# A change to a kernel

A Trainium2 kernel in raw Bass. Each change is traced through the code before it is run; then its result is given, and at the end why.

## The inputs

The reference program's inputs, by name, type and shape:

~~~text
L0_attn_x: float32 [8, 1024, 128]
L0_attn_w_wave: float32 [128, 24]
L0_attn_b_wave: float32 [24]
L0_attn_w_query: float32 [128, 128]
L0_attn_b_query: float32 [128]
L0_attn_key_weight: float32 [16]
L0_attn_w_se1: float32 [128, 32]
L0_attn_b_se1: float32 [32]
L0_attn_w_se2: float32 [32, 128]
L0_attn_b_se2: float32 [128]
L0_attn_w_out: float32 [128, 128]
L0_ffn_shared_w1: float32 [512, 128]
L0_ffn_shared_w2: float32 [128, 512]
L0_ffn_experts_w1: float32 [8, 512, 128]
L0_ffn_experts_w2: float32 [8, 128, 512]
L0_ffn_gate_w: float32 [8, 128]
~~~

## The kernel

This version passes the check below. Parts that the changes do not touch are left out, as marked.

~~~python
from contextlib import ExitStack
import concourse.bass as bass
from concourse import mybir
def build_program(nc, x, w_wave, b_wave, w_query, b_query, key_weight, w_se1, b_se1, w_se2, b_se2,
                  w_out, shared_w1, shared_w2, experts_w1, experts_w2, gate_w, out):
    F32, F32R, BF16 = mybir.dt.float32, mybir.dt.float32r, mybir.dt.bfloat16
    U32 = mybir.dt.uint32
    ALU = mybir.AluOpType
    ACT = mybir.ActivationFunctionType
    AX = mybir.AxisListType.X
    P = 128
    B, L, C = x.shape
    NT = L // P
    NH = w_wave.shape[1] // 3
    D = C // NH
    NW, NQ = w_wave.shape[1], w_query.shape[1]
    NP = NW + NQ
    MAXK = 16
    NK = MAXK + 1
    NE = experts_w1.shape[0]
    HID = experts_w1.shape[1]
    NHC = HID // P
    HALF = L // 2
    EPS = 1e-5
    LOW, HIGH = 264, 336
    MAGIC = float(3 * 2 ** 22)
    NU = 2 * (NE + 1)
    HB = P // 2
    NJ = L // HB
    def window(j):
        first, end = j * HB - LOW, j * HB + HIGH
        if first < 0:
            return 0, 0, 0, -(-end // P)
        if end > L:
            c = first // P
            return 0, c, c * P, NT - c
        copy = 1 if first % P == SHIFTS[1] else 2
        return copy, first // P, first, -(-(end - first) // P)
    SHIFTS = (0, (-LOW) % P, (HB - LOW) % P)
    SLOTS = [(j, i) for j in range(NJ) for i in range(window(j)[3])]
    SLOTS_BEFORE = [sum(window(k)[3] for k in range(j)) for j in range(NJ + 1)]
    NS = len(SLOTS)
    WMAX = P * max(window(j)[3] for j in range(NJ))
    MISS = -256.0
    UNITS_AFTER = (2, 2, 2, 2, 2, 2, 2, 1)
    NX, NWT = 2, 3
    ctx = ExitStack()
    with ctx:
        def sb(name, shape, dt=F32):
            return ctx.enter_context(nc.sbuf_tensor(name, shape, dt))
        def sem(name):
            return ctx.enter_context(nc.semaphore(name))
        ident = sb("ident", [P, P])
        ident_bf = sb("ident_bf", [P, P], BF16)
        rows = sb("rows", [P, L])
        half_ident = sb("half_ident", [P, HB])
# ... lines 57 to 65 left out
        se1_w = sb("se1_w", [P, C // 4])
# ... lines 67 to 70 left out
        gate_raw = sb("gate_raw", [NE, C])
        gate_wT = sb("gate_wT", [P, NE])
# ... lines 73 to 78 left out
        xnT = sb("xnT", [P, L])
# ... lines 80 to 95 left out
        slope_parts = sb("slope_parts", [P, 2, NT * NH], F32R)
# ... lines 97 to 115 left out
        slope_diag = sb("slope_diag", [P, 2, NH, HB], F32R)
# ... lines 117 to 135 left out
        se_tanh, se_lin = shared[0:C // 4, 0:L], shared[0:C // 4, L:2 * L]
        se_gate, out_tanh, attn = shared[:, 2 * L:3 * L], shared[:, 3 * L:4 * L], shared[:, 4 * L:5 * L]
        xn2 = shared[:, 5 * L:6 * L].rearrange("p (t c) -> p t c", t=NT)
        xn2T = shared[:, 6 * L:7 * L]
        next_xT = shared[:, 8 * L:9 * L]
        rdenom_wide = shared[:, 7 * L:8 * L].rearrange("p (n d) -> p n d", d=D)
        bank = [ctx.enter_context(nc.psum_tensor(f"bank{i}", [P, 512], F32)) for i in range(8)]
        turn = bank[0:NX]
        ahead_ps = bank[2]
        mixed = bank[3:5]
        misc = bank[4]
        up = bank[5:7]
        down = bank[7]
        NGW = 2 * (NE + 1)
        NG = 5 * NT
        NR = 2 * NT + NT * NH
        MAX_AT = 2 * NG + 2 * NR
        names = ("setup_consts setup_act setup_dve raw_loaded_even raw_loaded_odd small_loaded gate_turned "
                 "weights_turned weights_hi weights_free "
                 "x_loaded res_loaded var2_ready rstd2_ready var_ready rstd_ready xn_ready x_ready rows_moved xn_turned xnT_ready "
                 "proj_done proj_ready tanh_ready silu_ready wave_ready geometry geometry_twice "
                 "geometry_out params params_twice params_out max_ready max_rows_even max_rows_odd sums_ready "
                 "sums_exp sums_masked wide_ready candidates window_ready slopes_ready "
                 "first_candidates first_windows first_rows "
                 "exponents weights_ready mixed_slot gathered "
                 "rdenom_turned mix_ready se1_done se1_tanh se1_ready se2_done se2_tanh "
                 "gated out_done out_tanh_ready x1_ready xn2_ready xn2_turned xn2T_ready hi_ready lo_ready "
                 "logits_done logits_read gap_ready gap_tanh up_done silu_done down_done acc_done stored "
                 "dve_seq pool_seq").split()
        s = {n: sem(n) for n in names}
# ... lines 166 to 170 left out
            def __init__(self, eng, sem):
                self.eng, self.sem, self.n = eng, sem, 0
            def __call__(self, ins):
                self.n += 1
                ins.then_inc(self.sem, 1)
            def wait(self):
                self.eng.wait_ge(self.sem, self.n)
        def clear_semaphores():
            with nc.Block(no_gpsimd_drain=True) as block:
                @block.sync
                def _(sp):
                    for n in names[0::5]:
                        sp.sem_clear(s[n])
                @block.gpsimd
                def _(pool):
                    for n in names[1::5]:
                        pool.sem_clear(s[n])
                @block.scalar
                def _(act):
                    for n in names[2::5]:
                        act.sem_clear(s[n])
                @block.vector
                def _(dve):
                    for n in names[3::5]:
                        dve.sem_clear(s[n])
                @block.tensor
                def _(pe):
                    for n in names[4::5]:
                        pe.sem_clear(s[n])
        def setup():
            with nc.Block() as block:
                @block.sync
                def _(sp):
                    sp.dma_start(x_in[:], x_dram[:, 0:NT, :]).then_inc(s["x_loaded"], 16)
                    sp.wait_ge(s["x_loaded"], 16)
                @block.gpsimd
                def _(pool):
                    seq = Chain(pool, s["pool_seq"])
                    nc.gpsimd.memset(ident[:], 0.0)
                    seq(nc.gpsimd.memset(ident_bf[:], 0.0))
                    seq.wait()
                    for m in (ident, ident_bf):
                        nc.gpsimd.affine_select(out=m[:], in_=m[:], compare_op=ALU.not_equal, fill=1.0,
                                                base=0, pattern=[[-1, P]], channel_multiplier=1)
                    nc.gpsimd.memset(minus_half[:], -0.5)
                    iota = dict(allow_small_or_imprecise_dtypes=True)
                    nc.gpsimd.iota(rows[:], [[1, L]], base=0, channel_multiplier=0, **iota)
                    nc.gpsimd.iota(centers, [[P, NT]], base=0, channel_multiplier=1, **iota)
                    nc.gpsimd.iota(strides[:, 0:NK], [[1, NK]], base=0, channel_multiplier=0, **iota)
                    nc.gpsimd.iota(strides[:, NK:], [[-1, MAXK]], base=-1, channel_multiplier=0, **iota)
                    nc.gpsimd.iota(falling[:], [[-1, NK]], base=MAXK, channel_multiplier=0, **iota)
                    nc.gpsimd.iota(expert_ids[:], [[1, NE]], base=0, channel_multiplier=0,
                                   **iota).then_inc(s["setup_consts"], 1)
                @block.scalar
                def _(act):
                    small = [(w_proj[:, 0:NW], w_wave), (w_proj[:, NW:NP], w_query),
                             (bias_proj[:, 0:NW], b_wave.partition_broadcast(P)),
                             (bias_proj[:, NW:NP], b_query.partition_broadcast(P)),
                             (key_w[:, 0, :], key_weight.partition_broadcast(P)),
                             (se1_w[:], w_se1), (se2_w[:], w_se2),
                             (se1_b[:, 0:1], b_se1.rearrange("(p a) -> p a", a=1)),
                             (se2_b[:, 0:1], b_se2.rearrange("(p a) -> p a", a=1)),
                             (out_w[:], w_out), (gate_raw[:], gate_w)]
                    for dst, src in small:
                        act.dma_start(dst, src).then_inc(s["small_loaded"], 16)
                    act.wait_ge(s["gate_turned"], 1)
                    nc.scalar.activation(gate_wT[:], misc[:, 0:NE], ACT.Copy)
                @block.tensor
                def _(pe):
                    pe.wait_ge(s["setup_consts"], 1)
                    pe.wait_ge(s["small_loaded"], 16 * 11)
                    nc.tensor.transpose(misc[:, 0:NE], gate_raw[:], ident[0:NE, 0:NE]
                                        ).then_inc(s["gate_turned"], 1)
                @block.vector
                def _(dve):
                    dve.wait_ge(s["setup_consts"], 1)
                    for hf in range(2):
                        for i in range(2):
                            nc.vector.tensor_copy(pick[:, hf, i * HB:(i + 1) * HB], ident[:, hf * HB:(hf + 1) * HB])
                    nc.vector.tensor_tensor(half_ident[:], ident[:, 0:HB], ident[:, HB:P], ALU.add)
                    nc.vector.tensor_reduce(stats[:, 0, 0:2, 0:4], ident[:].rearrange(
                        "p (g q d) -> p q g d", q=2, d=D), AX, ALU.add).then_inc(s["dve_seq"], 1)
                    dve.wait_ge(s["dve_seq"], 1)
                    nc.vector.tensor_reduce(parity[:], stats[:, 0, 0:2, 0:4], AX, ALU.add)
                    for r in range(2):
                        for h in range(NH):
                            for i in range(2):
                                nc.vector.tensor_scalar(miss_diag[0:HB, r, h, i * HB:(i + 1) * HB],
                                                        ident[0:HB, 0:HB], MISS, None, ALU.mult)
                    for k in range(2):
                        nc.vector.tensor_scalar(miss[HB:HB + 2, k, :], rows[HB:HB + 2, 0:WMAX], 0.0, 1.0,
                                                ALU.mult, ALU.add)
                    dve.wait_ge(s["small_loaded"], 16 * 11)
                    for h in range(1, NH):
                        nc.vector.tensor_copy(key_w[:, h, :], key_w[:, 0, :])
                    nc.vector.tensor_scalar(se1_b[:, 1:2], se1_b[:, 0:1], 0.5, None, ALU.mult)
                    nc.vector.tensor_scalar(se2_b[:, 1:2], se2_b[:, 0:1], 0.5, None, ALU.mult)
                    nc.vector.tensor_scalar(out_w[:], out_w[:], 0.5, None, ALU.mult)
        def step(b, attention, ffn, ahead):
# ... lines 270 to 272 left out
            def ffn_units(n):
                for _ in range(n):
                    plan.extend(units.pop(0) if units else [])
            def begin(n):
                plan.extend([("exponent", n), ("exp", n)])
# ... lines 278 to 292 left out
            if attention:
                begun = 0
                for t in range(NT):
                    for n in range(SLOTS_BEFORE[2 * t], SLOTS_BEFORE[2 * t + 2]):
                        if n >= begun:
                            begin(n)
                            begun = n + 1
                        if n - NX >= SLOTS_BEFORE[2 * t]:
                            plan.append(("product", n - NX))
                        j, i = SLOTS[n]
                        if i == window(j)[3] - 1:
                            plan += behind[j]
                    last = SLOTS_BEFORE[2 * t + 2] - 1
                    count = UNITS_AFTER[t]
                    unit = units.pop(0) if units and count else []
                    plan += unit[0:1] + [("product", last - 1)] + unit[1:2] + [("product", last)]
                    if count > 1:
                        plan += unit[NHC:] + unit[2:NHC]
                        ffn_units(count - 2)
                        unit = units.pop(0) if units else []
                        plan += unit[0:NHC]
                    else:
                        plan += unit[2:NHC]
                    plan.append(("gather", t))
                    if t + 1 < NT:
                        for n in range(last + 1, last + 1 + NX):
                            begin(n)
                            begun = n + 1
                    plan += unit[NHC:]
                for k in range(5):
                    plan.append(("post", k))
                    if k < 4:
                        ffn_units(1)
# ... lines 326 to 337 left out
            def expert_of(m):
                return m // (NE + 1), (m - 1) % (NE + 1) if m % (NE + 1) else NE
            with nc.Block(no_gpsimd_drain=True) as block:
                @block.sync
                def _(sp):
                    def load_max_rows(t, done):
                        for part in range(2):
                            sp.dma_start(miss_diag[HB + part:HB + part + 1, t % 2].bitcast(F32),
                                         max_parts[t * NH:(t + 1) * NH, part, :].bitcast(F32)).then_inc(done, 16)
                    def store(hf):
                        sp.dma_start(out_dram[:, bass.ds((b - 1) * NT + hf * NT // 2, NT // 2), :],
                                     acc[:, hf * NT // 2:(hf + 1) * NT // 2]).then_inc(s["stored"], 16)
                    if attention:
                        sp.dma_start(x_res[:], x_dram[:, bass.ds(b * NT, NT), :]).then_inc(s["res_loaded"], 16)
                        for a in range(2):
                            r = SHIFTS[a + 1]
                            sp.dma_start(moved[0:P - r, a], xn[r:P, 0:NT - 1]).then_inc(s["rows_moved"], 16)
                            sp.dma_start(moved[P - r:P, a], xn[0:r, 1:NT]).then_inc(s["rows_moved"], 16)
                        if ahead:
                            sp.dma_start(x_in[:], x_dram[:, bass.ds((b + 1) % B * NT, NT), :]
                                         ).then_inc(s["x_loaded"], 16)
                        for t in range(2, NT):
                            sp.wait_ge(s["exponents"], SLOTS_BEFORE[2 * t - 2])
                            load_max_rows(t, max_rows[t % 2])
                    if ffn:
                        sp.wait_ge(s["acc_done"], NE + 1)
                        store(0)
                    if ahead:
                        sp.wait_ge(s["max_ready"], 1)
                        for t in range(2):
                            load_max_rows(t, s["first_rows"])
                    if ffn:
                        sp.wait_ge(s["acc_done"], 2 * (NE + 1))
                        store(1)
                        sp.wait_ge(s["stored"], 32)
                    if attention:
                        sp.wait_ge(max_rows[0], 16 * (NT - 2))
                        sp.wait_ge(max_rows[1], 16 * (NT - 2))
                        sp.wait_ge(s["rows_moved"], 64)
                        sp.wait_ge(s["res_loaded"], 16)
                    if ahead:
                        sp.wait_ge(s["first_rows"], 64)
                        if attention:
                            sp.wait_ge(s["x_loaded"], 16)
                @block.gpsimd
                def _(pool):
                    seq = Chain(pool, s["pool_seq"])
                    def reciprocal_root(a):
                        pool.wait_ge(s[("var_ready", "var2_ready")[a]], 1)
                        nc.gpsimd.tensor_tensor(rstd[:, a], var_eps[:, a], minus_half[:, a], ALU.pow
                                                ).then_inc(s[("rstd_ready", "rstd2_ready")[a]], 1)
                    def base(j, first=False):
                        _, _, lo, chunks = window(j)
                        w = chunks * P
                        k = j % 2
                        of = twice[:, k].rearrange("p (i t) -> p i t", t=NT)[:, :, j // 2:j // 2 + 1]
                        if first:
                            pool.wait_ge(s["geometry_out"], 1)
                            if attention:
                                pool.wait_ge(s["window_ready"], NJ - 2)
                        elif j >= 4:
                            pool.wait_ge(s["window_ready"], j - 3)
                        r = samp[:, k, 0:w]
                        seq(nc.gpsimd.tensor_scalar(r, rows[:, lo:lo + w], of[:, 3], of[:, 4], ALU.mult, ALU.add))
                        seq.wait()
                        nc.gpsimd.tensor_scalar(r, r, MAGIC, MAGIC - MAXK, ALU.add, ALU.max
                                                ).then_inc(s["first_candidates" if first else "candidates"], 1)
                    def terms(part):
                        a = part % 2
                        v = sums[:, a].rearrange("p (t h) k -> p t h k", t=NT)
                        if part < 2:
                            seq(nc.gpsimd.tensor_tensor(
                                v, (slope_s[:], slope_e)[a].unsqueeze(3).broadcast_to([P, NT, NH, NK]),
                                kept[:].unsqueeze(2).broadcast_to([P, NT, NH, NK]), ALU.mult))
                        elif part < 4:
                            seq.wait()
                            nc.gpsimd.tensor_tensor(
                                v, v, neg_max[:].unsqueeze(3).broadcast_to([P, NT, NH, NK]), ALU.add
                                ).then_inc(s["sums_ready"], 1)
                        else:
                            pool.wait_ge(s["sums_exp"], 1)
                            nc.gpsimd.tensor_tensor(
                                v, v, some[:].unsqueeze(2).broadcast_to([P, NT, NH, NK]), ALU.mult
                                ).then_inc(s["sums_masked"], 1)
                    for what, n in plan:
                        if what == "ffn norm" and n == 0:
                            reciprocal_root(1)
                        elif what == "ahead root":
                            reciprocal_root(0)
                        elif what == "ahead" and n == 11:
                            base(0, first=True)
                            base(1, first=True)
                        elif what == "base":
                            base(n)
                        elif what == "sums" and n != 4 and n != 7:
                            terms(n if n < 4 else n - 1)
                @block.scalar
                def _(act):
                    def copy(dst, src):
                        return nc.scalar.activation(dst, src, ACT.Copy)
                    def load_weights(batch):
                        for g in range(4 * batch, min(4 * batch + 4, NGW)):
                            e = g % (NE + 1)
                            w1, w2 = (experts_w1[e], experts_w2[e]) if e < NE else (shared_w1, shared_w2)
                            src = w1.rearrange("(k p) d -> p k d", p=P) if g <= NE else w2
                            dst = raw[:, g % 8, :]
                            if g <= NE:
                                dst = dst.rearrange("p (k d) -> p k d", d=C)
                            act.dma_start(dst, src).then_inc(raw_loaded[batch % 2], 16)
                    def keep_weights(g):
                        act.wait_ge(s["weights_turned"], g + 1)
                        e = g % (NE + 1)
                        dst = w1_hi[:, e, :] if g <= NE else w2T[:, e].rearrange("p k d -> p (k d)")
                        copy(dst, up[g % 2][:]).then_inc(s["weights_hi"], 1)
                        if g % 4 == 3:
                            load_weights(g // 4 + 2)
                    def ffn_head():
                        for i in range(2):
                            act.wait_ge(s["xn2_turned"], i + 1)
                            copy(xT_hi[:, i * HALF:(i + 1) * HALF], up[i][:]).then_inc(s["hi_ready"], 1)
                            copy(xn2T[:, i * HALF:(i + 1) * HALF], up[i][:]).then_inc(s["xn2T_ready"], 1)
                    def gap_tanh():
                        act.wait_ge(s["gap_ready"], 1)
                        nc.scalar.activation(gap[:], gap[:], ACT.Tanh, scale=0.5).then_inc(s["gap_tanh"], 1)
                    def prepare(part):
                        if part in (2, 3):
                            i = part - 2
                            act.wait_ge(s["xn_turned"], i + 1)
                            copy(next_xT[:, i * HALF:(i + 1) * HALF], ahead_ps[:]).then_inc(s["xnT_ready"], 1)
                        elif part == 7:
                            act.wait_ge(s["proj_ready"], 3)
# ... lines 469 to 483 left out
                    def exps(n):
                        act.wait_ge(s["exponents"], n + 1)
                        if n >= NWT:
                            act.wait_ge(s["mixed_slot"], n - NWT + 1)
                        nc.scalar.activation(weightT[:, n % NWT], turn[n % NX][:], ACT.Exp
                                             ).then_inc(s["weights_ready"], 1)
                    def sums_exp():
                        act.wait_ge(s["sums_ready"], 2)
                        flat = sums[:].rearrange("p a n k -> p (a n k)")
                        nc.scalar.activation(flat, flat, ACT.Exp).then_inc(s["sums_exp"], 1)
                    def unit(n):
                        m, k = n // NHC, n % NHC
                        if m >= 2 and k == 0:
                            act.wait_ge(s["down_done"], m - 1)
                        act.wait_ge(s["up_done"], n + 1)
                        nc.scalar.activation(hidden[:, m % 2, k, :], up[n % 2][:], ACT.Silu
                                             ).then_inc(s["silu_done"], 1)
                    def post(part):
                        for i in range(2):
                            half = slice(i * HALF, (i + 1) * HALF)
                            if part == 1:
                                act.wait_ge(s["se1_done"], i + 1)
                                nc.scalar.activation(se_tanh[:, half], mixed[i][0:C // 4, :], ACT.Tanh,
                                                     scale=0.5, bias=se1_b[:, 1:2]).then_inc(s["se1_tanh"], 1)
                            elif part == 2:
                                act.wait_ge(s["se2_done"], i + 1)
                                nc.scalar.activation(se_gate[:, half], turn[i][:], ACT.Tanh,
                                                     scale=0.5, bias=se2_b[:, 1:2]).then_inc(s["se2_tanh"], 1)
                            elif part == 3 + i:
# ... lines 513 to 536 left out
                def _(pe):
                    def turn_all(src, banks, signal):
                        for i, ps in enumerate(banks):
                            turn_four(lambda t: src(4 * i + t), ps, signal)
                    def turn_four(src, ps, signal):
                        for t in range(4):
                            ins = nc.tensor.transpose(ps[:, t * P:(t + 1) * P], src(t), ident[:])
                        ins.then_inc(s[signal], 1)
                    def turn_weights(g):
                        if g % 4 == 0:
                            pe.wait_ge(raw_loaded[g // 4 % 2], 16 * (4 * (g // 8) + min(4, NGW - g)))
                        if g >= 2:
                            pe.wait_ge(s["weights_hi"], g - 1)
                            pe.wait_ge(s["weights_free"], min(g - 1, NE + 1))
                        for k in range(NHC):
                            ins = nc.tensor.transpose(up[g % 2][:, k * P:(k + 1) * P],
                                                      raw[:, g % 8, k * P:(k + 1) * P], ident[:])
                        ins.then_inc(s["weights_turned"], 1)
                    def ffn_turn():
                        pe.wait_ge(s["xn2_ready"], 1)
                        turn_all(lambda t: xn2[:, t, :], up, "xn2_turned")
                    def ffn_logits():
                        pe.wait_ge(s["xn2T_ready"], 2)
                        for t in range(NT):
                            ins = nc.tensor.matmul(down[:, t * NE:(t + 1) * NE], xn2T[:, t * P:(t + 1) * P],
                                                   gate_wT[:], start=True, stop=True)
                        ins.then_inc(s["logits_done"], 1)
# ... lines 564 to 584 left out
                    def geometry_twice():
                        pe.wait_ge(s["geometry"], 1)
                        pe.wait_ge(s["proj_ready"], 3)
                        for hf in range(2):
                            ins = nc.tensor.matmul(ahead_ps[:, hf * NG:(hf + 1) * NG], pick[:, hf, :], token[:, 0:NG],
                                                   start=True, stop=True)
                        ins.then_inc(s["geometry_twice"], 1)
                    def params_twice():
                        pe.wait_ge(s["params"], 1)
                        pe.wait_ge(s["geometry_out"], 1)
                        for hf in range(2):
                            nc.tensor.matmul(ahead_ps[:, 2 * NG + hf * NR:2 * NG + (hf + 1) * NR], pick[:, hf, :],
                                             token[:, NG:NG + NR], start=True, stop=True)
                        nc.tensor.transpose(ahead_ps[0:NT * NH, MAX_AT:MAX_AT + P],
                                            neg_max[:].rearrange("p t h -> p (t h)"), ident[:]
                                            ).then_inc(s["params_twice"], 1)
                    def exponent(n):
                        j, i = SLOTS[n]
                        k = j % 2
                        if i == 0 and j >= 2:
                            pe.wait_ge(s["window_ready"], j - 1)
                            pe.wait_ge(s["slopes_ready"], j - 1)
                        if i == 0 and j >= 4:
                            pe.wait_ge(max_rows[j // 2 % 2], 32 * (j // 4))
                        if n >= NX:
                            pe.wait_ge(s["weights_ready"], n - NX + 1)
                        cols = slice(i * P, (i + 1) * P)
                        nc.tensor.matmul(turn[n % NX][:], dist[:, k, cols],
                                         slope_diag[:, k].rearrange("p h l -> p (h l)"), start=True, stop=False)
                        nc.tensor.matmul(turn[n % NX][:], miss[:, k, cols],
                                         miss_diag[:, j // 2 % 2, :, k * HB:(k + 1) * HB], start=False, stop=True
                                         ).then_inc(s["exponents"], 1)
                    def product(n):
                        j, i = SLOTS[n]
                        copy, c0, _, chunks = window(j)
                        pe.wait_ge(s["weights_ready"], n + 1)
                        if copy and i == 0:
                            pe.wait_ge(s["rows_moved"], 64)
                        if i == 0 and j >= 4:
                            pe.wait_ge(s["gathered"], j // 2 - 1)
                        rows_of = xn[:, c0 + i, :] if copy == 0 else moved[:, copy - 1, c0 + i, :]
                        for g in range(4):
                            ins = nc.tensor.matmul(mixed[j // 2 % 2][32 * g:32 * g + 32, j % 2 * P:(j % 2 + 1) * P],
                                                   rows_of[:, 32 * g:32 * g + 32], weightT[:, n % NWT, g * P:(g + 1) * P],
                                                   start=i == 0, stop=i == chunks - 1)
                        ins.then_inc(s["mixed_slot"], 1)
                    def unit_up(n):
                        m, k = n // NHC, n % NHC
                        hf, e = expert_of(m)
# ... lines 634 to 656 left out
                        ins.then_inc(s["down_done"], 1)
                    def post(part):
                        if part == 0:
                            pe.wait_ge(s["wide_ready"], 1)
                            pe.wait_ge(s["weights_ready"], NS)
                            turn_all(lambda t: rdenom_wide[:, t * NH:(t + 1) * NH, :].rearrange("p h d -> p (h d)"),
                                     turn, "rdenom_turned")
                            return
                        for i in range(2):
                            half = slice(i * HALF, (i + 1) * HALF)
                            if part == 1:
                                pe.wait_ge(s["mix_ready"], i + 1)
                                nc.tensor.matmul(mixed[i][0:C // 4, :], se1_w[:], xnT[:, half],
                                                 start=True, stop=True).then_inc(s["se1_done"], 1)
                            elif part == 2:
                                pe.wait_ge(s["se1_ready"], i + 1)
                                nc.tensor.matmul(turn[i][:], se2_w[:], se_lin[:, half],
                                                 start=True, stop=True).then_inc(s["se2_done"], 1)
                            elif part == 3 + i:
                                pe.wait_ge(s["gated"], i + 1)
# ... lines 677 to 701 left out
                def _(dve):
                    seq = Chain(dve, s["dve_seq"])
                    V = nc.vector
                    def step_of(ins):
                        seq(ins)
                        seq.wait()
                    def over(a, n):
                        return a.unsqueeze(2).broadcast_to([P, a.shape[1], n])
                    def norm(a, src, var_done):
                        for t in range(NT):
                            ins = V.bn_stats(stats[:, a, t, :], src[:, t, :])
                        step_of(ins)
                        for t in range(NT):
                            ins = V.bn_aggr(mean_var[:, a, t, :], stats[:, a, t, :])
                        step_of(ins)
                        V.tensor_scalar(var_eps[:, a], mean_var[:, a, :, 1], EPS, None, ALU.add
                                        ).then_inc(s[var_done], 1)
                    def normalize(a, src, dst, rstd_done, done):
                        dve.wait_ge(s[rstd_done], 1)
                        for t in range(NT):
                            ins = V.tensor_scalar(dst[:, t, :], src[:, t, :], mean_var[:, a, t, 0:1],
                                                  rstd[:, a, t:t + 1], ALU.subtract, ALU.mult)
                        ins.then_inc(s[done], 1)
# ... lines 725 to 738 left out
                    def gate_table():
                        dve.wait_ge(s["gap_tanh"], 1)
                        V.tensor_scalar(gate12[:, 0], gap[:], -0.5, 0.5, ALU.mult, ALU.add)
                        step_of(V.tensor_scalar(gate12[:, 1], gap[:], 0.5, 0.5, ALU.mult, ALU.add))
                        for i, dst in enumerate((gates, picked)):
                            step_of(V.tensor_tensor(dst[:], expert_ids[:].unsqueeze(1).broadcast_to([P, NT, NE]),
                                                    over(top_idf[:, :, i], NE), ALU.is_equal))
                            step_of(V.tensor_tensor(dst[:], dst[:], over(gate12[:, i], NE), ALU.mult))
                        seq(V.tensor_tensor(gates[:], gates[:], picked[:], ALU.add))
                    def ffn_low():
                        for i in range(2):
                            half = slice(i * HALF, (i + 1) * HALF)
                            dve.wait_ge(s["hi_ready"], i + 1)
                            dve.wait_ge(s["xn2T_ready"], i + 1)
                            V.tensor_tensor(xT_lo[:, half], xn2T[:, half], xT_hi[:, half].bitcast(F32),
                                            ALU.subtract).then_inc(s["lo_ready"], 1)
                    def prepare(part):
                        if part == 0:
# ... lines 757 to 777 left out
                            parameters()
                        elif part == 10:
                            parameters_twice()
                        elif part == 11:
                            for j in range(2):
                                base(j, first=True)
                                slopes(j, first=True)
                    def silus():
                        dve.wait_ge(s["tanh_ready"], 1)
                        step_of(V.tensor_scalar(half_tanh, half_tanh, 0.5, 0.5, ALU.mult, ALU.add))
                        V.tensor_tensor(proj, proj, half_tanh, ALU.mult).then_inc(s["silu_ready"], 1)
                        dve.wait_ge(s["silu_ready"], 1)
                        qw = half_tanh[:, :, 0:NQ]
                        step_of(V.tensor_tensor(qw, proj[:, :, NW:NP],
                                                key_w[:].rearrange("p h d -> p (h d)").unsqueeze(1).broadcast_to([P, NT, NQ]),
                                                ALU.mult))
                        seq(V.tensor_reduce(qk[:], qw.rearrange("p t (h d) -> p t h d", d=D), AX, ALU.add))
# ... lines 795 to 841 left out
                    def parameters_twice():
# ... lines 843 to 848 left out
                        seq(V.tensor_copy(slope_parts[:], late[:, :, 2 * NT:]))
                        step_of(V.tensor_copy(max_parts[:, 0, :], ahead_ps[0:NT * NH, MAX_AT:MAX_AT + P]))
                        V.tensor_tensor(max_parts[:, 1, :], ahead_ps[0:NT * NH, MAX_AT:MAX_AT + P],
                                        max_parts[:, 0, :].bitcast(F32), ALU.subtract).then_inc(s["max_ready"], 1)
                        seq.wait()
                        low = slope_parts[HB:P]
                        step_of(V.tensor_tensor(low, late[HB:P, :, 2 * NT:], low.bitcast(F32), ALU.subtract))
                    def base(j, first=False):
                        _, _, lo, chunks = window(j)
                        w = chunks * P
                        k = j % 2
                        of = twice[:, k].rearrange("p (i t) -> p i t", t=NT)[:, :, j // 2:j // 2 + 1]
                        if first:
                            dve.wait_ge(s["first_candidates"], j + 1)
                            seq.wait()
                        else:
                            dve.wait_ge(s["candidates"], j - 1)
                        wait_exponents(j, first)
                        p, d = place[:, k, 0:w], dist[:, k, 0:w]
                        r = samp[:, k, 0:w]
                        step_of(V.tensor_scalar(r, r, MAGIC + MAXK, MAGIC, ALU.min, ALU.subtract))
                        step_of(V.tensor_scalar(p, r[0:HB], of[0:HB, 0], of[0:HB, 2], ALU.mult, ALU.add))
                        bits = r.bitcast(U32)
                        seq(V.tensor_scalar(bits, bits, 0x7FFFFFFF, None, ALU.bitwise_and))
                        step_of(V.scalar_tensor_tensor(p, p, of[0:HB, 1], rows[0:HB, lo:lo + w],
                                                       ALU.add, ALU.subtract))
                        V.tensor_scalar(d, r, of[:, 5], of[:, 6], ALU.min, ALU.max)
                        step_of(V.tensor_scalar(above[:, 0:w], p, 1.0, None, ALU.is_ge))
                        V.scalar_tensor_tensor(miss[0:HB, k, 0:w], p, 0.0, above[:, 0:w], ALU.is_lt, ALU.add
                                               ).then_inc(s["first_windows" if first else "window_ready"], 1)
                    def wait_exponents(j, first):
                        if not first:
                            dve.wait_ge(s["exponents"], SLOTS_BEFORE[j - 1])
                        elif attention:
                            dve.wait_ge(s["exponents"], SLOTS_BEFORE[NJ - 1 + j])
                    def slopes(j, first=False):
                        wait_exponents(j, first)
                        part = slope_parts[:, j % 2, j // 2 * NH:(j // 2 + 1) * NH].bitcast(F32)
                        V.tensor_tensor(slope_diag[:, j % 2], half_ident[:].unsqueeze(1).broadcast_to([P, NH, HB]),
                                        over(part, HB), ALU.mult
                                        ).then_inc(s["first_windows" if first else "slopes_ready"], 1)
                    def denominators():
                        dve.wait_ge(s["sums_masked"], 2)
                        step_of(V.tensor_reduce(sum_zu[:], sums[:], AX, ALU.add))
                        step_of(V.scalar_tensor_tensor(denom[:], sum_zu[:, 0], 1e-8, sum_zu[:, 1], ALU.mult, ALU.add))
                        step_of(V.reciprocal(rdenom[:], denom[:]))
                        V.tensor_copy(rdenom_wide, over(rdenom[:], D)).then_inc(s["wide_ready"], 1)
                    def gather(t):
                        dve.wait_ge(s["mixed_slot"], SLOTS_BEFORE[2 * t + 2])
                        part = mixed[t % 2][:, 0:2 * P].rearrange("p (j q l) -> p q j l", j=2, q=2)
                        dst = xnT[:, t * P:(t + 1) * P].rearrange("p (j l) -> p j l", j=2)
                        step_of(V.tensor_scalar(dst, part[:, 0], parity[:, 0:1], None, ALU.mult))
                        V.scalar_tensor_tensor(dst, part[:, 1], parity[:, 1:2], dst, ALU.mult, ALU.add
                                               ).then_inc(s["gathered"], 1)
                    def unit(m):
                        hf, e = expert_of(m)
# ... lines 905 to 920 left out
                    def post(part):
                        if part == 0:
                            dve.wait_ge(s["gathered"], NT)
                            for i in range(2):
                                half = slice(i * HALF, (i + 1) * HALF)
                                dve.wait_ge(s["rdenom_turned"], i + 1)
                                V.tensor_tensor(xnT[:, half], xnT[:, half], turn[i][:], ALU.mult
                                                ).then_inc(s["mix_ready"], 1)
                            return
                        for i in range(2):
                            half = slice(i * HALF, (i + 1) * HALF)
                            if part == 1:
                                dve.wait_ge(s["se1_tanh"], i + 1)
                                step_of(V.tensor_scalar(se_lin[:, half], mixed[i][0:C // 4, :],
                                                        se1_b[:, 0:1], 0.5, ALU.add, ALU.mult))
                                V.scalar_tensor_tensor(se_lin[:, half], se_tanh[:, half], 1.0, se_lin[:, half],
                                                       ALU.add, ALU.mult).then_inc(s["se1_ready"], 1)
                            elif part == 2:
                                dve.wait_ge(s["se2_tanh"], i + 1)
                                V.scalar_tensor_tensor(xnT[:, half], se_gate[:, half], 1.0, xnT[:, half],
# ... lines 941 to 951 left out
                    for what, n in plan:
                        if what == "weights" and n <= NE:
                            dve.wait_ge(s["weights_hi"], n + 1)
                            V.tensor_tensor(w1_lo[:, n, :], up[n % 2][:], w1_hi[:, n, :].bitcast(F32),
                                            ALU.subtract).then_inc(s["weights_free"], 1)
                        elif what == "ffn norm" and n == 0:
                            norm(1, x1, "var2_ready")
# ... lines 959 to 966 left out
                        elif what == "ahead":
                            prepare(n)
                        elif what == "base":
                            base(n)
                        elif what == "sums" and n == 7:
                            denominators()
                        elif what == "slopes":
                            slopes(n)
                        elif what == "gather":
                            gather(n)
                        elif what == "down":
                            unit(n)
                        elif what == "post":
                            post(n)
# ... lines 981 to 988 left out
_INS = ['L0_attn_x', 'L0_attn_w_wave', 'L0_attn_b_wave', 'L0_attn_w_query', 'L0_attn_b_query',
# ... lines 990 to 992 left out
def kernel(**inputs):
# ... lines 994 to 998 left out
    for name in _INS:
        a = np.ascontiguousarray(inputs[name])
        arrays[f"in_{name}"] = a
        args.append(nc.dram_tensor(f"in_{name}", a.shape, mybir.dt.from_np(a.dtype), kind="ExternalInput").ap())
    shape = inputs['L0_attn_x'].shape
    result = nc.dram_tensor("out_x", shape, mybir.dt.float32, kind="ExternalOutput").ap()
# ... lines 1005 to 1008 left out
~~~

## The check

Each version is built for the chip and then run in the instruction-level simulator with its race detector on. The run must end, and the outputs must be finite and agree with the reference within bounds. A version can fail by a data race, a semaphore race, a deadlock, NaN or inf, wrong values, a read of memory that it has not written, or a refusal by the build. The simulator fills memory that was never written with NaN and refuses most reads of bytes that still belong to an earlier tile.

## Change 1, to the kernel above

~~~diff
--- before.py
+++ after.py
@@ -43,7 +43,8 @@
     WMAX = P * max(window(j)[3] for j in range(NJ))
     MISS = -256.0
     UNITS_AFTER = (2, 2, 2, 2, 2, 2, 2, 1)
-    NX, NWT = 2, 3
+    NX, NWT = 3, 3
+    LAG = 2
     ctx = ExitStack()
     with ctx:
         def sb(name, shape, dt=F32):
@@ -141,9 +142,9 @@
         rdenom_wide = shared[:, 7 * L:8 * L].rearrange("p (n d) -> p n d", d=D)
         bank = [ctx.enter_context(nc.psum_tensor(f"bank{i}", [P, 512], F32)) for i in range(8)]
         turn = bank[0:NX]
-        ahead_ps = bank[2]
-        mixed = bank[3:5]
-        misc = bank[4]
+        ahead_ps = bank[3]
+        mixed = bank[4]
+        gate_ps = (mixed, turn[2])
         up = bank[5:7]
         down = bank[7]
         NGW = 2 * (NE + 1)
@@ -156,7 +157,7 @@
                  "proj_done proj_ready tanh_ready silu_ready wave_ready geometry geometry_twice "
                  "geometry_out params params_twice params_out max_ready max_rows_even max_rows_odd sums_ready "
                  "sums_exp sums_masked wide_ready candidates window_ready slopes_ready "
-                 "first_candidates first_windows first_rows "
+                 "parts_ready first_candidates first_windows first_rows "
                  "exponents weights_ready mixed_slot gathered "
                  "rdenom_turned mix_ready se1_done se1_tanh se1_ready se2_done se2_tanh "
                  "gated out_done out_tanh_ready x1_ready xn2_ready xn2_turned xn2T_ready hi_ready lo_ready "
@@ -234,12 +235,12 @@
                     for dst, src in small:
                         act.dma_start(dst, src).then_inc(s["small_loaded"], 16)
                     act.wait_ge(s["gate_turned"], 1)
-                    nc.scalar.activation(gate_wT[:], misc[:, 0:NE], ACT.Copy)
+                    nc.scalar.activation(gate_wT[:], mixed[:, 0:NE], ACT.Copy)
                 @block.tensor
                 def _(pe):
                     pe.wait_ge(s["setup_consts"], 1)
                     pe.wait_ge(s["small_loaded"], 16 * 11)
-                    nc.tensor.transpose(misc[:, 0:NE], gate_raw[:], ident[0:NE, 0:NE]
+                    nc.tensor.transpose(mixed[:, 0:NE], gate_raw[:], ident[0:NE, 0:NE]
                                         ).then_inc(s["gate_turned"], 1)
                 @block.vector
                 def _(dve):
@@ -297,8 +298,8 @@
                         if n >= begun:
                             begin(n)
                             begun = n + 1
-                        if n - NX >= SLOTS_BEFORE[2 * t]:
-                            plan.append(("product", n - NX))
+                        if n - LAG >= SLOTS_BEFORE[2 * t]:
+                            plan.append(("product", n - LAG))
                         j, i = SLOTS[n]
                         if i == window(j)[3] - 1:
                             plan += behind[j]
@@ -315,7 +316,7 @@
                         plan += unit[2:NHC]
                     plan.append(("gather", t))
                     if t + 1 < NT:
-                        for n in range(last + 1, last + 1 + NX):
+                        for n in range(last + 1, last + 1 + LAG):
                             begin(n)
                             begun = n + 1
                     plan += unit[NHC:]
@@ -402,6 +403,17 @@
                         seq.wait()
                         nc.gpsimd.tensor_scalar(r, r, MAGIC, MAGIC - MAXK, ALU.add, ALU.max
                                                 ).then_inc(s["first_candidates" if first else "candidates"], 1)
+                    def slopes(j, first=False):
+                        if first:
+                            pool.wait_ge(s["parts_ready"], 1)
+                        if not first:
+                            pool.wait_ge(s["exponents"], SLOTS_BEFORE[j - 1])
+                        elif attention:
+                            pool.wait_ge(s["exponents"], SLOTS_BEFORE[NJ - 1 + j])
+                        part = slope_parts[:, j % 2, j // 2 * NH:(j // 2 + 1) * NH].bitcast(F32)
+                        nc.gpsimd.tensor_tensor(slope_diag[:, j % 2], half_ident[:].unsqueeze(1).broadcast_to([P, NH, HB]),
+                                        part.unsqueeze(2).broadcast_to([P, NH, HB]), ALU.mult
+                                        ).then_inc(s["first_windows" if first else "slopes_ready"], 1)
                     def terms(part):
                         a = part % 2
                         v = sums[:, a].rearrange("p (t h) k -> p t h k", t=NT)
@@ -427,8 +439,12 @@
                         elif what == "ahead" and n == 11:
                             base(0, first=True)
                             base(1, first=True)
+                            slopes(0, first=True)
+                            slopes(1, first=True)
                         elif what == "base":
                             base(n)
+                        elif what == "slopes":
+                            slopes(n)
                         elif what == "sums" and n != 4 and n != 7:
                             terms(n if n < 4 else n - 1)
                 @block.scalar
@@ -503,7 +519,7 @@
                             half = slice(i * HALF, (i + 1) * HALF)
                             if part == 1:
                                 act.wait_ge(s["se1_done"], i + 1)
-                                nc.scalar.activation(se_tanh[:, half], mixed[i][0:C // 4, :], ACT.Tanh,
+                                nc.scalar.activation(se_tanh[:, half], gate_ps[i][0:C // 4, :], ACT.Tanh,
                                                      scale=0.5, bias=se1_b[:, 1:2]).then_inc(s["se1_tanh"], 1)
                             elif part == 2:
                                 act.wait_ge(s["se2_done"], i + 1)
@@ -620,11 +636,11 @@
                         pe.wait_ge(s["weights_ready"], n + 1)
                         if copy and i == 0:
                             pe.wait_ge(s["rows_moved"], 64)
-                        if i == 0 and j >= 4:
-                            pe.wait_ge(s["gathered"], j // 2 - 1)
+                        if i == 0 and j % 2 == 0 and j:
+                            pe.wait_ge(s["gathered"], j // 2)
                         rows_of = xn[:, c0 + i, :] if copy == 0 else moved[:, copy - 1, c0 + i, :]
                         for g in range(4):
-                            ins = nc.tensor.matmul(mixed[j // 2 % 2][32 * g:32 * g + 32, j % 2 * P:(j % 2 + 1) * P],
+                            ins = nc.tensor.matmul(mixed[32 * g:32 * g + 32, j % 2 * P:(j % 2 + 1) * P],
                                                    rows_of[:, 32 * g:32 * g + 32], weightT[:, n % NWT, g * P:(g + 1) * P],
                                                    start=i == 0, stop=i == chunks - 1)
                         ins.then_inc(s["mixed_slot"], 1)
@@ -660,13 +676,13 @@
                             pe.wait_ge(s["wide_ready"], 1)
                             pe.wait_ge(s["weights_ready"], NS)
                             turn_all(lambda t: rdenom_wide[:, t * NH:(t + 1) * NH, :].rearrange("p h d -> p (h d)"),
-                                     turn, "rdenom_turned")
+                                     turn[0:2], "rdenom_turned")
                             return
                         for i in range(2):
                             half = slice(i * HALF, (i + 1) * HALF)
                             if part == 1:
                                 pe.wait_ge(s["mix_ready"], i + 1)
-                                nc.tensor.matmul(mixed[i][0:C // 4, :], se1_w[:], xnT[:, half],
+                                nc.tensor.matmul(gate_ps[i][0:C // 4, :], se1_w[:], xnT[:, half],
                                                  start=True, stop=True).then_inc(s["se1_done"], 1)
                             elif part == 2:
                                 pe.wait_ge(s["se1_ready"], i + 1)
@@ -781,7 +797,6 @@
                         elif part == 11:
                             for j in range(2):
                                 base(j, first=True)
-                                slopes(j, first=True)
                     def silus():
                         dve.wait_ge(s["tanh_ready"], 1)
                         step_of(V.tensor_scalar(half_tanh, half_tanh, 0.5, 0.5, ALU.mult, ALU.add))
@@ -852,7 +867,8 @@
                                         max_parts[:, 0, :].bitcast(F32), ALU.subtract).then_inc(s["max_ready"], 1)
                         seq.wait()
                         low = slope_parts[HB:P]
-                        step_of(V.tensor_tensor(low, late[HB:P, :, 2 * NT:], low.bitcast(F32), ALU.subtract))
+                        V.tensor_tensor(low, late[HB:P, :, 2 * NT:], low.bitcast(F32), ALU.subtract
+                                        ).then_inc(s["parts_ready"], 1)
                     def base(j, first=False):
                         _, _, lo, chunks = window(j)
                         w = chunks * P
@@ -881,12 +897,6 @@
                             dve.wait_ge(s["exponents"], SLOTS_BEFORE[j - 1])
                         elif attention:
                             dve.wait_ge(s["exponents"], SLOTS_BEFORE[NJ - 1 + j])
-                    def slopes(j, first=False):
-                        wait_exponents(j, first)
-                        part = slope_parts[:, j % 2, j // 2 * NH:(j // 2 + 1) * NH].bitcast(F32)
-                        V.tensor_tensor(slope_diag[:, j % 2], half_ident[:].unsqueeze(1).broadcast_to([P, NH, HB]),
-                                        over(part, HB), ALU.mult
-                                        ).then_inc(s["first_windows" if first else "slopes_ready"], 1)
                     def denominators():
                         dve.wait_ge(s["sums_masked"], 2)
                         step_of(V.tensor_reduce(sum_zu[:], sums[:], AX, ALU.add))
@@ -895,7 +905,7 @@
                         V.tensor_copy(rdenom_wide, over(rdenom[:], D)).then_inc(s["wide_ready"], 1)
                     def gather(t):
                         dve.wait_ge(s["mixed_slot"], SLOTS_BEFORE[2 * t + 2])
-                        part = mixed[t % 2][:, 0:2 * P].rearrange("p (j q l) -> p q j l", j=2, q=2)
+                        part = mixed[:, 0:2 * P].rearrange("p (j q l) -> p q j l", j=2, q=2)
                         dst = xnT[:, t * P:(t + 1) * P].rearrange("p (j l) -> p j l", j=2)
                         step_of(V.tensor_scalar(dst, part[:, 0], parity[:, 0:1], None, ALU.mult))
                         V.scalar_tensor_tensor(dst, part[:, 1], parity[:, 1:2], dst, ALU.mult, ALU.add
@@ -931,7 +941,7 @@
                             half = slice(i * HALF, (i + 1) * HALF)
                             if part == 1:
                                 dve.wait_ge(s["se1_tanh"], i + 1)
-                                step_of(V.tensor_scalar(se_lin[:, half], mixed[i][0:C // 4, :],
+                                step_of(V.tensor_scalar(se_lin[:, half], gate_ps[i][0:C // 4, :],
                                                         se1_b[:, 0:1], 0.5, ALU.add, ALU.mult))
                                 V.scalar_tensor_tensor(se_lin[:, half], se_tanh[:, half], 1.0, se_lin[:, half],
                                                        ALU.add, ALU.mult).then_inc(s["se1_ready"], 1)
@@ -970,8 +980,6 @@
                             base(n)
                         elif what == "sums" and n == 7:
                             denominators()
-                        elif what == "slopes":
-                            slopes(n)
                         elif what == "gather":
                             gather(n)
                         elif what == "down":
~~~

### Trace

1. The diff, in order.
- Constants: `NX` 2→3, `NWT` stays 3, new `LAG = 2`.
- Banks: `turn` = 0–2, `ahead_ps` = 3, `mixed` = bank 4 alone, `gate_ps` = (bank 4, bank 2); `misc` is gone.
- `names` gains `parts_ready`.
- Setup: the gate transpose and its copy use `mixed[:, 0:NE]`.
- Plan: products and the two early begins use `LAG`.
- Pool: new `slopes`, called in "ahead" 11 and at "slopes".
- ACT, PE and DVE post part 1: `gate_ps[i]`.
- PE product: one bank and a new `gathered` wait; post 0 uses `turn[0:2]`.
- DVE: `slopes` removed; the last instruction of `parameters_twice` increments `parts_ready` instead of `dve_seq`; `gather` reads the single bank.

2. Bank map. Banks 0–2, 3, 4, 5–6 and 7 are now turn, ahead, mixed, up and down. The eight are used once, except that bank 2 is also `gate_ps[1]` and bank 4 also `gate_ps[0]`. Setup writes bank 4 and ACT reads it after `gate_turned`, inside a block that ends before any product. Remaining uses of `misc`, or of `mixed` as a list, could only sit in left-out lines (prepare, post parts 3 and 4); nothing printed still names `misc` or indexes `mixed` as a list.

3. Exponent rotation. Slots 0, 1, 2 write banks 0, 1, 2 with no weights wait, as the first users in the block. Slot 3 writes bank 0 after `weights_ready >= 1`, so exps(0) has read it. Slot n waits for n-2, which is exps(n-3) on the same bank. exps(n) waits `mixed_slot >= n-2`, which is product(n-3), the previous reader of `weightT[:, n % 3]`. Both rotations close.

4. Can the order deadlock? Inside a tile the plan gives begin(n), then product(n-2), so product(n-3) stands before exponent(n) on PE. At a tile's end: product(last-1), product(last), gather, begin(last+1), begin(last+2). exps(last+2) needs product(last-1) done (`mixed_slot >= last`), already issued. In the next tile, n = last+1 and last+2 are skipped as begun, and n = last+3 is begun and followed by product(last+1). The final tile ends with products last-1 and last, matching a lag of two. No product is missed or repeated.

5. One product bank. For j = 2 the first product waits `gathered >= 1`, for j = 4 it waits 2, for j = 14 it waits 7. gather(t) follows `mixed_slot >= SLOTS_BEFORE[2t+2]`, and its increment is on its second reader. The first reader is finished by `step_of`. Odd j shares the tile with its even partner and writes columns 128–255. Its `start` clears the written bits of the bank's quadrant, but the even group is complete by then, since PE issues MATMULs in program order and they complete so. The Trainium skill (PSUM) says that clears touch bits, not data, so the even columns survive. PE's wait for gather(t) comes after that tile's own products, so no cycle forms.

6. The post stage. DVE waits `gathered >= NT` before `mix_ready`, so se1 half 0 may write bank 4. Half 1 writes bank 2, whose last exponent was read by an exp: PE waited `weights_ready >= NS` in post 0. `turn[0:2]` keeps eight transposes, four per bank; three banks would have asked for tiles 8–11. DVE reads `gate_ps[i]` after `se1_tanh`, hence after ACT's read of the same bank. se2 writes banks 0 and 1 after `se1_ready`, later than DVE's multiplies with those banks.

7. Pool `slopes`: operands. All three are in SBUF, so the ban on PSUM for GpSimd is met. The inputs are a [P, NH, HB] broadcast of `half_ident` and a broadcast of `slope_parts` viewed as F32; the output is F32R like before. Every product is either zero or the already rounded part, so the values do not change. `half_ident` comes from setup, on DVE, an earlier block.

8. Is `slope_parts` finished when Pool first reads it? `seq(V.tensor_copy(slope_parts[:], ...))` is covered by the `seq.wait()` before the low half is subtracted. The subtraction increments `parts_ready`, and Pool waits for 1. Both halves are therefore complete.

9. Does DVE miss the lost wait after that subtraction? Its later base(0, first) uses `samp`, `twice`, `place`, `above`, `dist`, `rows` and `miss`, not `slope_parts`. `seq.wait()` still covers the counted earlier instructions. The writes of `twice` in `parameters_twice` are left out, but they stand before the counted max-part copy that is waited for.

10. `slope_diag` overwrites. slopes(j) waits `exponents >= SLOTS_BEFORE[j-1]`: every slot of window j-2, the previous reader of half j%2. For first, j = 0 waits for windows through NJ-2, and j = 1 for all NS. PE reads a new half after `slopes_ready >= j-1`. Only Pool increments that, for j = 2, 3, ... in order, so the count names the right windows.

11. Pool's queue now blocks on exponents; is there a cycle? PE can issue window j-2 without any later Pool item: it needs slopes(j-2) and base(j-2), which come earlier in the plan. In "ahead" 11 Pool issues base 0, base 1, then the slopes; DVE waits only on the bases. The lines of `behind` are left out, but Pool, ACT, PE and DVE walk the same plan, and the previous DVE version waited for the same exponent counts at the same item.

12. New cross-engine hazard: DVE writes next-batch `slope_parts` while Pool may still read the old ones. `parameters_twice` takes its data from PE's `params_twice`. PE waits `slopes_ready >= NJ-2` at window NJ-1's first exponent. If the ahead item follows that exponent, the chain Pool → PE → DVE orders the write. The item's position is left out; "ahead" 11 needs all NS exponents, so it does lie past them, and nothing printed puts part 10 earlier.

13. Block end. `no_gpsimd_drain=True` means Pool's last slopes need a waiter before the next step's exponent(0). They still increment `first_windows`, four in all with the two DVE bases. The waiter of `first_windows` is left out; a wait for four covers both engines. `parts_ready` is waited by Pool, and the strided clears include it.

14. Weighing: lag, bank and slot counts all agree, and `gathered` is tightened by one tile exactly as the loss of the second bank requires. The riskiest new access is Pool's read and write in `slopes`, closed by `parts_ready`, by the exponent waits, and by PE's `slopes_ready`. What remains rests on left-out lines: the wait on `first_windows`, and the place of ahead part 10. The forecast is a pass, with a data race around the moved slopes as the main residual.

Verdict before the run: it passes the check (chance of passing: 75 in 100).

### Result

The version failed with a semaphore race.

~~~text
SemaphoreRace: PE (I-574) clears semaphore 144:first_windows from 4 to 0 but is not ordered after these increments of it, which may then land after it:
  Pool (I-293) (incremented it to 1)
  Pool (I-295) (incremented it to 2)
~~~

## Trying a fix

The message names PE's clear of `first_windows` (I-574) and Pool's two increments of it, I-293 and I-295. These are `slopes(0, first=True)` and `slopes(1, first=True)`, which change 1 moved from DVE to Pool. The step block ends with `no_gpsimd_drain=True`, so Pool's completions need a waiter. The total of 4 is right, two from DVE's bases and two from Pool, but no printed line waits for it. Step 13 saw the need but supposed a waiter in left-out lines; the race shows that none covers Pool. A repair can count all four before the block ends. SP already closes `first_rows` that way under `if ahead`. Pool's `slopes_ready` has PE's waits, up to 14 of 14.

~~~diff
--- before.py
+++ after.py
@@ -379,4 +379,5 @@
                     if ahead:
                         sp.wait_ge(s["first_rows"], 64)
+                        sp.wait_ge(s["first_windows"], 4)
                         if attention:
                             sp.wait_ge(s["x_loaded"], 16)
~~~

SP now leaves the block only after all four increments, so PE's clear, and the next step's reads of `slope_diag`, follow Pool's work. Every step with `ahead` makes exactly four, and nothing printed waits on SP after this point, so a deadlock is unlikely. The main residual is the one in step 12: if ahead part 10 stands before window 15's first exponent, DVE may overwrite `slope_parts` under Pool's reads. A pass is more likely than not. Chance of passing: 77 in 100.

The patched version passed the check.

The run confirms that SP's wait orders all four increments before the clear; the patched version was not run on a chip. It cures the fault. Pool's two first slopes can no longer run past the block's end. That every `ahead` step makes exactly four rests on left-out plan lines, though the passing run agrees. Step 12's doubt about part 10 raised no race, but its place in the plan stays unprinted.

## Why change 1 failed

A clear must be ordered after every earlier increment of its semaphore, by the message. Before the change DVE made all four, and the flag names only GpSimd's drain. The two increments that moved to Pool had no wait to order them before the block's end; the code of the block's end itself is not printed.

A chip can be exposed too (not run): the Trainium skill's PSUM page has sequencer instructions wait only until earlier instructions are dispatched. The same gap can leave `slope_diag` unfinished, and `exponent` shows no wait for windows 0 and 1 in the next step.

The trace in hindsight. Step 13 reached the right place and then closed it on an assumption: "The waiter of `first_windows` is left out". A wait for four would cover both engines, as the patch shows, but no such wait was there. The step had stated the danger itself, that Pool's last slopes need a waiter.

The printed code gave reason for doubt. SP's closing waits in the failing version list `first_rows` but not `first_windows`. Pool's "ahead" 11 ends with the two slopes and no wait. `exponent` waits for windows and slopes only `if i == 0 and j >= 2`. With every increment on DVE before, the kernel passed the check without a wait that covers all four.

Step 12 has a weak inference: that "ahead" 11 needs NS exponents does not place part 10 after window NJ-1's first exponent. The order stays unproved there, though the patched version passed with no fault reported.

Steps 3 to 5 recount correctly: slot n waits for n-2, exps(n) for n-2, and product j = 14 for `gathered` 7. Step 14 ranked a data race at the moved slopes as the main residual, near the place but of another kind; it also named the wait on `first_windows` as resting on left-out lines. Its claim that Pool's access in `slopes` is closed by `slopes_ready` holds only for j >= 2: the first two slopes increment `first_windows` instead.

To carry over. When work moves to Pool inside a block built with `no_gpsimd_drain=True`, see that a wait or a drain orders each moved instruction's completion, directly or through a later one, before anything after the block that relies on it, the clear of its semaphore included.
